# A change to a kernel

A Trainium2 kernel in Tile for eight cores. Each change is traced through the code before it is run; then its result is given, and at the end why.

## The inputs

From the reference program:

~~~python
kernel_name = 'mk_prb_d1_jaxref_r4_a04eaa'
~~~

The reference program's inputs, by name, type and shape, before any split over the cores:

~~~text
L0_attn_hidden_states: bfloat16 [4, 1024, 256]
L0_attn_Wq: bfloat16 [256, 256]
L0_attn_bq: bfloat16 [256]
L0_attn_Wk: bfloat16 [256, 256]
L0_attn_bk: bfloat16 [256]
L0_attn_Wv: bfloat16 [256, 256]
L0_attn_bv: bfloat16 [256]
L0_attn_Wo: bfloat16 [256, 256]
L0_attn_bo: bfloat16 [256]
L0_attn_emb_rel_k: bfloat16 [1, 9, 16]
L0_attn_emb_rel_v: bfloat16 [1, 9, 16]
L0_ffn_gate_w: bfloat16 [256, 8]
L0_ffn_gate_b: bfloat16 [8]
L0_ffn_w1: bfloat16 [8, 256, 1024]
L0_ffn_w3: bfloat16 [8, 256, 1024]
L0_ffn_w2: bfloat16 [8, 1024, 256]
~~~

## The kernel

This version passes the check below. Parts that the changes do not touch are left out, as marked.

~~~python
import ml_dtypes
import numpy as np
import concourse.bass as bass
import concourse.dve_ops as dve_ops
from concourse import mybir
from concourse.bass import IndirectOffsetOnAxis
from concourse.libnrt import PhysicalAddress, logical_to_physical_core_id
from concourse.replica_groups import get_dma_mask_from_physical
BF = mybir.dt.bfloat16
F32 = mybir.dt.float32
I32 = mybir.dt.int32
U32 = mybir.dt.uint32
ALU = mybir.AluOpType
AF = mybir.ActivationFunctionType
AX = mybir.AxisListType
PSUM = bass.MemoryType.PSUM
DRAM = bass.MemoryType.DRAM
ENG = mybir.EngineType
def input_shard_spec():
    return {"L0_attn_hidden_states": (("core_a", "core_b"), None, None)}
def chip_route(node, src, dst):
    ps = logical_to_physical_core_id(src, node)
    pd = logical_to_physical_core_id(dst, node)
    return get_dma_mask_from_physical(ps, pd), PhysicalAddress.from_phys(pd)
def constants():
# ... lines 26 to 31 left out
    selc = np.zeros((128, 4, 4, 16))
# ... lines 33 to 46 left out
    cf = np.concatenate([mq, np.tile(512.0 * np.arange(8), (128, 1)), hm.reshape(128, 8), np.tile(hm64, (1, 1)), np.tile(np.arange(512.0), (128, 1))], 1)
    r, c, m = np.arange(16), np.arange(16), np.arange(9)
    c9 = ((c[None, None] - r[None, :, None] + 4) % 16 == m[:, None, None]).astype(float)
    cv = np.tile(c9[:, :, None, :], (1, 1, 4, 1)).reshape(9, 1024)
# ... lines 51 to 53 left out
def kernel(tc, ins, outs):
    nc = tc.nc
    V, S, G, T, SP = nc.vector, nc.scalar, nc.gpsimd, nc.tensor, nc.sync
# ... lines 57 to 65 left out
    with ExitStack() as ctx:
        def pool(name, bufs=1, **k):
            return ctx.enter_context(tc.tile_pool(name=name, bufs=bufs, **k))
        cst = pool("cst")
        dram = pool("dram", space=DRAM)
        wk = pool("wk", bufs=2)
        pp = pool("pp", bufs=5)
        wA = pool("wA", bufs=4)
        psS = pool("psS", bufs=3, space=PSUM)
        psO = pool("psO", bufs=1, space=PSUM)
        psM = pool("psM", bufs=1, space=PSUM)
        sched = ExitStack()
        sched.enter_context(tc.manual_schedule())
        def ct(shape, dt=BF, name=None):
            return cst.tile(shape, dt, name=name)
        def mbank(shape, dt=F32, name="mb"):
            return psM.tile(shape, dt, name=name, tag="m")
        def sbank(shape, dt=F32, name="sb"):
            return psS.tile(shape, dt, name=name, tag="s")
        cb = ct([128, 948], name="cb")
        S.dma_start(out=cb[:, 0:128], in_=cb_d[:, 0:128])
        ident, bmask = cb[:, 0:128], cb[:, 128:264]
        upp, ones = cb[:, 264:392], cb[:, 392:520]
        selc = cb[:, 520:776].rearrange("p (g m) -> p g m", g=4)
# ... lines 90 to 92 left out
        wq, wk_, wv = (ct([128, 2, 256], name=n) for n in ("wq", "wk_", "wv"))
        def load_w(eng, t, nm):
            eng.dma_start(out=t[:], in_=a[nm][:, :].rearrange("(k p) f -> p k f", p=128))
# ... lines 96 to 102 left out
        cf = ct([128, 534], F32, name="cf")
        bqk = ct([128, 4], name="bqk")
        S.dma_start(out=bqk[:, 0:2], in_=a["bq"][:].rearrange("(g p) -> p g", p=128), allow_slow_non_contiguous=True)
        S.dma_start(out=cf[:, 0:22], in_=cf_d[:, 0:22])
        ek9 = ct([9, 8, 16], name="ek9")
        ekp = a["emb_rel_k"][0, :, :]
        S.dma_start(out=ek9[:], in_=bass.AP(ekp.tensor, ekp.offset, [[16, 9], [0, 8], [1, 16]]))
        c9 = ct([9, 1280], name="c9")
        S.dma_start(out=c9[:, 0:256], in_=c9_d[:, 0:256])
        load_w(S, wk_, "Wk")
        S.dma_start(out=bqk[:, 2:4], in_=a["bk"][:].rearrange("(g p) -> p g", p=128), allow_slow_non_contiguous=True)
# ... lines 114 to 125 left out
        def load_w13(e, z):
            t = wA.tile([128, 2, 1024], BF, name=("w1t", "w3t")[z])
            SP.dma_start(out=t[:], in_=a[("w1", "w3")[z]][e].rearrange("(k p) f -> p k f", p=128))
            wt[e] = wt.get(e, ()) + (t,)
        def load_w2(e):
            w2t = wA.tile([128, 8, 256], BF, name="w2t")
            SP.dma_start(out=w2t[:], in_=a["w2"][e].rearrange("(k p) f -> p k f", p=128))
            wt[e] = wt[e] + (w2t,)
# ... lines 134 to 136 left out
        rs_d = dram.tile([4, 16, 4, 512], BF, name="rs_d")
# ... lines 138 to 145 left out
        y_sb = ct([128, 2, 4, 256], name="y_sb")
# ... lines 147 to 157 left out
        hi = ct([128, 8, 256], name="hi")
        xT = ct([128, 2, 1024], name="xT")
        def stats(ks):
            for k in ks:
                V.bn_stats(out=st[:, k, :], in_=x_sb[:, k, :])
            for k in ks:
                V.bn_aggr(out=mv[:, k, :], in_=st[:, k, :])
        def rstds(k0, k1):
            S.activation(out=lnv[:, k0:k1], in_=mv[:, k0:k1, 1], func=AF.Ln, bias=epst[:])
            S.activation(out=rstd[:, k0:k1], in_=lnv[:, k0:k1], func=AF.Exp, scale=-0.5)
        def normalise(ks, eng):
            for k in ks:
                eng.tensor_scalar(out=hi[:, k, :], in0=x_sb[:, k, :], scalar1=mv[:, k, 0:1], scalar2=rstd[:, k:k + 1], op0=ALU.subtract, op1=ALU.mult)
        def transposes(ks, src, dst, bank):
            n = len(ks)
            ps = bank([128, 2, n * 128], BF, name="trp")
            for i, k in enumerate(ks):
                for d in range(2):
                    T.transpose(out=ps[:, d, i * 128:(i + 1) * 128], in_=src[:, k, d * 128:(d + 1) * 128], identity=ident)
            k0 = ks[0]
            return ps, (dst[:, :, k0 * 128:(k0 + n) * 128])
        qm = ct([128, 2, 2, 512], name="qm")
        kT = ct([128, 2, 1024], name="kT")
        bqkf = ct([128, 4], F32, name="bqkf")
        bqm = ct([128, 1], F32, name="bqm")
        def proj_q(gg, bank, act=False):
            ps = bank([128, 512], name="qps")
            for k in range(2):
                T.matmul(out=ps[:], lhsT=wq[:, k, gg * 128:(gg + 1) * 128], rhs=xT[:, k, 0:512], start=k == 0, stop=k == 1)
            for z in range(2):
                if z and act:
                    S.activation(out=qm[:, gg, z, :], in_=ps[:], func=AF.Identity, bias=bqm[:], scale=cf[:, 1:2])
                else:
                    V.tensor_scalar(out=qm[:, gg, z, :], in0=ps[:], scalar1=bqkf[:, gg:gg + 1], scalar2=cf[:, z:z + 1], op0=ALU.add, op1=ALU.mult)
        def proj_k(gg, c, bank, act):
            ps = bank([128, 512], name="kps")
            for k in range(2):
                T.matmul(out=ps[:], lhsT=wk_[:, k, gg * 128:(gg + 1) * 128], rhs=xT[:, k, c * 512:(c + 1) * 512], start=k == 0, stop=k == 1)
            dst = kT[:, gg, c * 512:(c + 1) * 512]
            if act:
                S.activation(out=dst, in_=ps[:], func=AF.Identity, bias=bqkf[:, 2 + gg:3 + gg])
            else:
                V.tensor_scalar(out=dst, in0=ps[:], scalar1=bqkf[:, 2 + gg:3 + gg], scalar2=None, op0=ALU.add)
        def proj_v(ts, bank=mbank):
            ps = bank([128, len(ts), 256], name="vps")
            for i, t in enumerate(ts):
                for k in range(2):
                    T.matmul(out=ps[:, i, :], lhsT=xT[:, k, t * 128:(t + 1) * 128], rhs=wv[:, k, :], start=(i == 0 and k == 0), stop=k == 1, skip_group_check=True)
            for i, t in enumerate(ts):
                V.tensor_tensor(out=vs[:, t, :, 0:16], in0=ps[:, i, :].rearrange("p (h d) -> p h d", d=16), in1=bvb[:].rearrange("p (h d) -> p h d", d=16), op=ALU.add)
        e2 = ct([128, 256], name="e2")
        ek = ct([128, 2, 16, 4, 16], name="ek")
        def build_ek():
            ps = mbank([128, 256], name="ekps")
            T.matmul(out=ps[:], lhsT=ek9[:].rearrange("m h d -> m (h d)"), rhs=c9[:, 0:256], start=True, stop=True)
            V.tensor_copy(out=e2[:], in_=ps[:])
        def mask_ek(z):
            for g in range(4):
                V.tensor_scalar(out=ek[:, z, :, g, :], in0=e2[:].rearrange("p (r c) -> p r c", c=16), scalar1=cf[:, 10 + 4 * z + g:11 + 4 * z + g], scalar2=None, op0=ALU.mult)
        at_t = {}
        def rel_k(hg, bank=mbank):
            gg, z = hg // 2, hg % 2
            ps = bank([64, 512], name="rsps")
            for r in range(16):
                T.matmul(out=ps[:, r::16], lhsT=ek[:, z, r].rearrange("p g c -> p (g c)"), rhs=qm[:, gg, z, r::16], start=r == 0, stop=True, skip_group_check=True)
            rs = wk.tile([64, 512], BF, name="rs_sb")
            V.tensor_copy(out=rs[:], in_=ps[:])
            SP.dma_start(out=rs_d[hg].rearrange("c g i -> g c i"), in_=rs[:])
            s = rs_d[hg]
            SP.dma_start(out=rsr[hg % 2][:, 4:2052], in_=bass.AP(s.tensor, s.offset, [[0, 8], [2048, 16], [1, 2048]]))
        def rel_mask(hg):
            R = rsr[hg % 2]
            at = wk.tile([128, 4, 4, 136], BF, name="at")
            ate = wk.tile([128, 4, 8], BF, name="ate")
            r4 = R[:, 4:2052].rearrange("p (g i) -> p g i", g=4)
            for z, sl in ((0, r4[:, :, 0:4]), (1, r4[:, :, 508:512])):
                V.tensor_tensor(out=ate[:, :, 4 * z:4 * z + 4], in0=sl, in1=emask[:, 4 * z:4 * z + 4].unsqueeze(1).to_broadcast([128, 4, 4]), op=ALU.mult)
            s = R[:, 0:136]
            V.tensor_tensor(out=at[:], in0=bass.AP(s.tensor, s.offset, [list(s.ap[0]), [512, 4], [128, 4], [1, 136]]),
                            in1=bmask.unsqueeze(1).unsqueeze(1).to_broadcast([128, 4, 4, 136]), op=ALU.mult)
            at_t[hg] = (at, ate)
# ... lines 239 to 244 left out
        V.tensor_copy(out=bqkf[:], in_=bqk[:])
        V.tensor_tensor(out=bqm[:], in0=bqkf[:, 0:1], in1=cf[:, 1:2], op=ALU.mult)
        build_ek()
        ps, dst = transposes([0, 1, 2, 3], hi, xT, sbank)
        S.activation(out=dst[:, 0], in_=ps[:, 0], func=AF.Copy)
        V.tensor_copy(out=dst[:, 1], in_=ps[:, 1])
        normalise([5, 6], G)
        normalise([7, 4], V)
        mask_ek(0)
        proj_q(0, sbank, True)
        ps, dst = transposes([4, 5, 6, 7], hi, xT, sbank)
        rel_k(0)
        S.activation(out=dst[:, 0], in_=ps[:, 0], func=AF.Copy)
        V.tensor_copy(out=dst[:, 1], in_=ps[:, 1])
        proj_k(0, 1, sbank, True)
        proj_k(0, 0, sbank, True)
        SP.dma_start(out=c9[:, 256:1280], in_=c9_d[:, 256:1280])
        ev9 = ct([9, 16], name="ev9")
        SP.dma_start(out=ev9[:], in_=a["emb_rel_v"][0, :, :])
# ... lines 264 to 271 left out
        wo = ct([128, 2, 256], name="wo")
# ... lines 273 to 277 left out
        y_d = dram.tile([4096, 256], BF, name="y_d")
        ev2 = ct([64, 256], name="ev2")
        evt = ct([64, 16, 4, 16], name="evt")
        def build_ev():
            ps = mbank([64, 256], name="evps")
            for r in range(16):
# ... lines 284 to 288 left out
        xr = ct([128, 4, 256], F32, name="xr")
        x32 = xr
        lo = ct([128, 4, 256], name="lo")
        lT = ct([128, 2, 512], name="lT")
        lg = ct([128, 4, 8], F32, name="lg")
        cw = ct([128, 4, 2], F32, name="cw")
        pm = ct([128, 4, 8], F32, name="pm")
        ixu = ct([128, 2, 4], U32, name="ixu")
# ... lines 297 to 299 left out
        posb = ct([128, 5, 8], F32, name="posb")
        def gate_lo():
            for k in range(4):
                G.tensor_scalar(out=x32[:, k, :], in0=x_sb[:, k, :], scalar1=mv[:, k, 0:1], scalar2=rstd[:, k:k + 1], op0=ALU.subtract, op1=ALU.mult)
            for k in range(4):
                G.tensor_tensor(out=lo[:, k, :], in0=x32[:, k, :], in1=hi[:, k, :], op=ALU.subtract)
        def gate_tr():
            ps, dst = transposes([0, 1, 2, 3], lo, lT, mbank)
            V.tensor_copy(out=dst, in_=ps[:])
        def gate_logits():
            lgp = mbank([128, 4, 8], name="lgp")
            for tt in range(4):
                n = 0
                for src in (xT, lT):
                    for k in range(2):
                        T.matmul(out=lgp[:, tt, :], lhsT=src[:, k, tt * 128:(tt + 1) * 128], rhs=gw[:, k, :], start=(tt == 0 and n == 0), stop=n == 3, skip_group_check=True)
                        n += 1
            V.tensor_tensor(out=lg[:], in0=lgp[:], in1=gbb[:].unsqueeze(1).to_broadcast([128, 4, 8]), op=ALU.add)
            mx = ct([128, 4, 8], F32, name="mx")
            mi = ct([128, 4, 8], U32, name="mi")
            for tt in range(4):
                V.max(out=mx[:, tt, :], in_=lg[:, tt, :])
            for tt in range(4):
                V.max_index(out=mi[:, tt, :], in_max=mx[:, tt, :], in_values=lg[:, tt, :])
            mif = ct([128, 4, 2], F32, name="mif")
            V.tensor_copy(out=mif[:], in_=mi[:, :, 0:2])
            for z in range(2):
                V.tensor_tensor(out=oh[:, z], in0=iot[:, 0:8].unsqueeze(1).to_broadcast([128, 4, 8]), in1=mif[:, :, z:z + 1].to_broadcast([128, 4, 8]), op=ALU.is_equal)
            V.tensor_tensor(out=msk[:], in0=oh[:, 0], in1=oh[:, 1], op=ALU.add)
            V.tensor_copy(out=mskb[:], in_=msk[:])
            dl = ct([128, 4], F32, name="dl")
            V.tensor_tensor(out=dl[:], in0=mx[:, :, 1], in1=mx[:, :, 0], op=ALU.subtract)
            ed = ct([128, 4], F32, name="ed")
            S.activation(out=ed[:], in_=dl[:], func=AF.Exp)
            e1 = ct([128, 4], F32, name="e1")
            def late():
                V.tensor_scalar(out=e1[:], in0=ed[:], scalar1=1.0, scalar2=None, op0=ALU.add)
                V.reciprocal(out=cw[:, :, 0], in_=e1[:])
                V.tensor_tensor(out=cw[:, :, 1], in0=cw[:, :, 0], in1=ed[:], op=ALU.mult)
            return late
        cni = ct([1, 3, 8], I32, name="cni")
        def gate_pos():
            pos = mbank([128, 5, 8], name="pos")
            for tt in range(5):
# ... lines 344 to 354 left out
            V.tensor_scalar(out=pm[:], in0=pm[:], scalar1=-1.0, scalar2=None, op0=ALU.add)
        def gate_index():
            ixf = ct([128, 2, 4], F32, name="ixf")
            tmp8 = ct([128, 2, 4, 8], F32, name="tmp8")
# ... lines 359 to 364 left out
        sr = {}
        def load_counts(nm, z):
            e, et = {"pe": (T, ENG.PE), "act": (S, ENG.Activation), "dve": (V, ENG.DVE)}[nm]
            _, vals = nc.values_load_multi_w_load_instructions(cni[0:1, z, :], engines=[et], min_val=1, max_val=512, skip_runtime_bounds_check_because="n is clamped to [1, 512] on DVE")
            for i0 in (0, 4):
                regs = [e.shape_register(z * 8 + i0 + i) for i in range(4)]
                e.move_shape(regs, [[(1, vals[i0 + i])] for i in range(4)])
                for i in range(4):
                    sr[nm, z, i0 + i] = regs[i]
        xgt = {}
        def gather(e):
            dv = sr["dve", 0, e]
            sel = wk.tile([128, 4, 512], BF, name="sel")
            for tt in range(4):
                V.tensor_scalar(out=sel[:, tt, :].shape_from_register(dv), in0=iot.shape_from_register(dv), scalar1=pm[:, tt, e:e + 1], scalar2=None, op0=ALU.is_equal)
            xg = wA.tile([128, 2, 512], BF, name="xg")
            xgt[e] = xg
            def mm():
                dp = sr["pe", 0, e]
                for k in range(2):
                    ps = mbank([128, 512], name="gps")
                    for tt in range(4):
                        T.matmul(out=ps[:].shape_from_register(dp), lhsT=hi[:, tt, k * 128:(k + 1) * 128], rhs=sel[:, tt, :].shape_from_register(dp), start=tt == 0, stop=tt == 3)
                    V.tensor_copy(out=xg[:, k, :].shape_from_register(dv), in_=ps[:].shape_from_register(dv))
            return mm
        class FFN:
            def __init__(self, e, f2):
                self.e, self.f2 = e, f2
            def fill(self):
                dp = sr["pe", 0, self.e]
                w1t, w3t = wt[self.e][:2]
                self.p2 = []
                for ft in (2 * self.f2, 2 * self.f2 + 1):
                    p2 = sbank([128, 2, 512], name="hps")
                    for z, w in enumerate((w1t, w3t)):
                        for k in range(2):
                            T.matmul(out=p2[:, z, :].shape_from_register(dp), lhsT=w[:, k, ft * 128:(ft + 1) * 128], rhs=xgt[self.e][:, k, :].shape_from_register(dp), start=k == 0, stop=k == 1)
                    self.p2.append(p2)
            def act(self):
                da, dv = sr["act", 0, self.e], sr["dve", 0, self.e]
                for i, p2 in enumerate(self.p2):
                    sl = wk.tile([128, 512], BF, name="sl")
                    S.activation(out=sl[:].shape_from_register(da), in_=p2[:, 0, :].shape_from_register(da), func=AF.Silu)
                    V.custom_op(dve_ops.TENSOR_MUL_SAT, out=hT[self.e % 4][:, 2 * self.f2 + i, :].shape_from_register(dv), in0=p2[:, 1, :].shape_from_register(dv),
                                in1=sl[:].shape_from_register(dv), s0=3.38e38, s1=-3.38e38)
            def post(self):
                pass
        def y_half(e, hf):
            h, w2t = hT[e % 4], wt[e][2]
            ps = mbank([128, 2, 256], name="yps")
            for i in range(2):
                s_ = 2 * hf + i
                z = (0, 1, 2, 2)[s_]
                for ft in range(8):
                    o_, r_ = ps[:, i, :], w2t[:, ft, :]
                    if z:
                        o_, r_ = o_.shape_from_register(sr["pe", z, e]), r_.shape_from_register(sr["pe", z, e])
                    T.matmul(out=o_, lhsT=h[:, ft, s_ * 128:(s_ + 1) * 128], rhs=r_, start=i == 0 and ft == 0, stop=ft == 7, skip_group_check=True)
                o_, i_ = y_sb[:, e % 2, s_, :], ps[:, i, :]
                if z:
                    o_, i_ = o_.shape_from_register(sr["dve", z, e]), i_.shape_from_register(sr["dve", z, e])
                V.tensor_copy(out=o_, in_=i_)
            if hf:
                if e < 4:
                    load_w2(e + 4)
                SP.dma_start(out=y_d[e * 512:(e + 1) * 512, :].rearrange("(s p) d -> p s d", p=128), in_=y_sb[:, e % 2])
        On = ct([128, 4, 256], name="On")
        rec = ct([128, 4, 4, 4], F32, name="rec")
        aT = ct([128, 2, 512], name="aT")
        O_t, pb_t, us_t = {}, {}, {}
        def win(t):
            w0, w1 = max(0, 128 * t - 4), min(512, 128 * t + 132)
            return w0, w1, w0 - (128 * t - 4)
        class Attn:
            def __init__(self, hg, t, first, last):
                self.hg, self.t, self.first, self.last = hg, t, first, last
                self.mid, self.end = [], []
            def fill(self):
                hg, t = self.hg, self.t
                gg, z = hg // 2, hg % 2
                self.S = [sbank([128, 2, 512], name="s_ps") for _ in range(2)]
                if t <= 4:
                    at, ate = at_t[hg]
                    for g in range(4):
                        bank = self.S[g // 2][:, g % 2, :]
                        if t < 4:
                            w0, w1, o = win(t)
                            T.matmul(out=bank[:, w0:w1], lhsT=ident, rhs=at[:, g, t, o:o + w1 - w0], start=True, stop=False, skip_group_check=True)
                        else:
                            T.matmul(out=bank[:, 0:4], lhsT=ident, rhs=ate[:, g, 0:4], start=True, stop=False, skip_group_check=True)
                            T.matmul(out=bank[:, 508:512], lhsT=ident, rhs=ate[:, g, 4:8], start=False, stop=False, skip_group_check=True)
                for g in range(4):
                    T.matmul(out=self.S[g // 2][:, g % 2, :], lhsT=kT[32 * g:32 * g + 32, gg, t * 128:(t + 1) * 128], rhs=qm[32 * g:32 * g + 32, gg, z, :],
                             start=t > 4, stop=True, tile_position=(32 * g, 0), skip_group_check=True)
            def act(self):
                hg, t = self.hg, self.t
                self.P = []
                if t <= 4 and hg not in pb_t:
                    pb_t[hg] = (wk.tile([128, 4, 4, 10, 16], BF, name="pb"), wk.tile([128, 4, 8], BF, name="pbe"))
                for u in range(2):
                    P = pp.tile([128, 2, 512], BF, name="P")
                    Pn = P[:].rearrange("p s (r m) -> p s m r", m=32)
                    S.activation(out=Pn, in_=self.S[u][:].rearrange("p s (m r) -> p s m r", r=16), func=AF.Exp)
                    self.P.append(P)
                    gs = slice(2 * u, 2 * u + 2)
                    E = V if u or hg == 3 else G
                    if t < 4:
                        m0, m1 = max(0, 8 * t - 1), min(32, 8 * t + 9)
                        o = m0 - (8 * t - 1)
                        n = m1 - m0
                        E.tensor_tensor(out=pb_t[hg][0][:, gs, t, o:o + n, :], in0=Pn[:, :, m0:m1, :], in1=bwide[:, o:o + n, :].unsqueeze(1).to_broadcast([128, 2, n, 16]), op=ALU.mult)
                    elif t == 4:
                        for z in range(2):
                            E.tensor_tensor(out=pb_t[hg][1][:, gs, 4 * z:4 * z + 4], in0=Pn[:, :, 31 * z, 12 * z:12 * z + 4],
                                            in1=emask[:, 4 * z:4 * z + 4].unsqueeze(1).to_broadcast([128, 2, 4]), op=ALU.mult)
            def post(self):
                hg, t = self.hg, self.t
                gg, z = hg // 2, hg % 2
                if self.first:
                    O_t[hg] = psO.tile([128, 4, 4, 17], F32, name="O", tag="o")
                O = O_t[hg]
                for u in range(2):
                    for s in range(2):
                        g = 2 * u + s
                        for tt in range(4):
                            T.matmul(out=O[:, tt, g, :], lhsT=self.P[u][:, s, tt * 128:(tt + 1) * 128], rhs=vs[:, t, 8 * gg + 2 * g + z, :],
                                     start=(self.first and g == 0 and tt == 0), stop=self.last, skip_group_check=True)
                    if u == 0:
                        for f in self.mid:
                            f()
                for f in self.end:
                    f()
                if self.last:
                    finish(hg)
        def u_mm(hg):
            ups = mbank([64, 512], name="ups")
            pb, pbe = pb_t[hg]
            n = 0
            for g in range(4):
                for t in range(4):
                    w0, w1, o = win(t)
                    T.matmul(out=ups[:, w0:w1], lhsT=selc[:, g, :], rhs=pb[:, g, t].rearrange("p m r -> p (m r)")[:, 12 + o:12 + o + w1 - w0], start=n == 0, stop=True, skip_group_check=True)
                    n += 1
                for z in range(2):
                    T.matmul(out=ups[:, 508 * z:508 * z + 4], lhsT=selc[:, g, :], rhs=pbe[:, g, 4 * z:4 * z + 4], start=False, stop=True, skip_group_check=True)
            us = wk.tile([64, 512], BF, name="us")
            V.tensor_copy(out=us[:], in_=ups[:])
            us_t[hg] = us
        def relv_mm(hg):
            O, us = O_t[hg], us_t[hg]
            for r in range(16):
                rr = r % 4
                T.matmul(out=O[32 * rr:32 * rr + 32, r // 4, :, 0:16], lhsT=us[:, r::16], rhs=evt[:, r].rearrange("p g d -> p (g d)"),
                         start=False, stop=True, tile_position=(0, 32 * rr), skip_group_check=True)
        def finish(hg):
            O = O_t[hg]
            V.reciprocal(out=rec[:, :, hg, :], in_=O[:, :, :, 16])
            V.tensor_tensor(out=On[:, :, hg * 64:hg * 64 + 64].rearrange("p t (h d) -> p t h d", d=16), in0=O[:, :, :, 0:16],
                            in1=rec[:, :, hg, :].unsqueeze(3).to_broadcast([128, 4, 4, 16]), op=ALU.mult)
        def o_transpose(gg, bank=mbank):
            ps = bank([128, 512], BF, name="ot")
            for tt in range(4):
                T.transpose(out=ps[:, tt * 128:(tt + 1) * 128], in_=On[:, tt, gg * 128:(gg + 1) * 128], identity=ident)
            V.tensor_copy(out=aT[:, gg, :].rearrange("p (m r) -> p r m", r=16), in_=ps[:].rearrange("p (r m) -> p r m", m=32))
        def wo_first():
            for k2 in range(2):
                ps = mbank([128, 2, 256], name="wops")
                for i in range(2):
                    k = 2 * k2 + i
                    T.matmul(out=ps[:, i, :], lhsT=aT[:, 0, k * 128:(k + 1) * 128], rhs=wo[:, 0, :], start=i == 0, stop=True, skip_group_check=True)
                V.tensor_tensor(out=xr[:, 2 * k2:2 * k2 + 2, :], in0=ps[:], in1=xr[:, 2 * k2:2 * k2 + 2, :], op=ALU.add)
        def xr_init():
            for k in range(4):
                G.tensor_tensor(out=xr[:, k, :], in0=x_sb[:, k, :], in1=bob[:], op=ALU.add)
        yg = ct([128, 2, 4, 256], name="yg")
        def combine_gather():
            for tt in range(4):
                for z in range(2):
                    G.indirect_dma_start(out=yg[:, z, tt, :], out_offset=None, in_=y_d[:, :], in_offset=IndirectOffsetOnAxis(ap=ixu[:, z, tt:tt + 1], axis=0))
        def combine_add():
            for tt in range(4):
                for z in range(2):
                    V.scalar_tensor_tensor(out=xr[:, tt, :], in0=yg[:, z, tt, :], scalar=cw[:, tt, z:z + 1], in1=xr[:, tt, :], op0=ALU.mult, op1=ALU.add)
        orders = [[5, 6, 4, 0, 1, 2, 3, 7]] + [list(range(8))] * 3
        steps = []
        for hg in range(4):
            for i, t in enumerate(orders[hg]):
                steps.append(Attn(hg, t, i == 0, i == 7))
        box = {}
        def put(n, *fs):
            steps[n].end.extend(fs)
        proj_v([5, 6])
        put(0, lambda: proj_v([4, 0]), gate_lo, lambda: rel_mask(0))
        put(1, lambda: proj_v([1, 2]), lambda: mask_ek(1))
        put(2, lambda: proj_v([3, 7]), lambda: rel_k(1))
        put(3, gate_tr)
        put(4, lambda: box.update(late=gate_logits()))
        put(5, gate_pos, lambda: box["late"](), build_ev)
        put(6, lambda: rel_mask(1), lambda: load_counts("dve", 0), lambda: proj_q(1, mbank))
        steps[7].mid.append(lambda: u_mm(0))
        put(7, lambda: relv_mm(0), lambda: box.update(g0=gather(0)))
        put(8, lambda: load_counts("pe", 0), lambda: box["g0"](), lambda: box.update(g1=gather(1)), xr_init)
        put(9, lambda: box["g1"](), lambda: box.update(g2=gather(2)), lambda: proj_k(1, 0, mbank, False))
        put(10, lambda: box["g2"](), lambda: box.update(g3=gather(3)), lambda: load_counts("act", 0))
        put(11, lambda: box["g3"](), lambda: rel_k(2), lambda: proj_k(1, 1, mbank, False))
        for hg in (1, 2, 3):
            put(8 * hg + 5, lambda hg=hg: u_mm(hg))
            put(8 * hg + 6, lambda hg=hg: relv_mm(hg))
        put(12, lambda: load_counts("pe", 1), lambda: load_counts("dve", 1), lambda: box.update(g=gather(4)), lambda: y_half(0, 0))
        put(13, lambda: box["g"](), lambda: load_counts("pe", 2), lambda: load_counts("dve", 2), lambda: y_half(0, 1), lambda: box.update(g=gather(5)))
        put(14, lambda: rel_mask(2), lambda: box["g"](), lambda: y_half(1, 0), lambda: box.update(g=gather(6)))
        put(15, lambda: box["g"](), lambda: y_half(1, 1), lambda: box.update(g=gather(7)))
        put(16, lambda: box["g"](), lambda: y_half(2, 0), lambda: o_transpose(0), gate_index)
        put(17, lambda: y_half(2, 1), lambda: rel_k(3), lambda: y_half(3, 0))
        put(18, wo_first, lambda: y_half(3, 1))
        for j, n in enumerate((19, 19, 20, 20, 21, 22, 23, 23)):
            put(n, lambda j=j: y_half(4 + j // 2, j % 2))
        put(20, lambda: rel_mask(3))
        put(24, combine_gather)
        put(30, combine_add)
        items = []
        for n, st_ in enumerate(steps):
            items.append(st_)
            if n in (11, 17):
                c = 0 if n == 11 else 4
                items += [FFN(e, f) for e in range(c, c + 4) for f in range(4)]
        items[0].fill()
        for i, it in enumerate(items):
            it.act()
            if i + 1 < len(items):
                items[i + 1].fill()
            it.post()
            if isinstance(it, FFN) and it.e < 4 and it.f2 == 3:
                load_w13(it.e + 4, 0)
                load_w13(it.e + 4, 1)
        mine = ct([128, 4, 256], name="mine")
        every = hall[:, 0:2].rearrange("p e f n -> p (e f n)").rearrange("p (r k d) -> p r k d", r=8, k=4)
        o_transpose(1)
        wp = sbank([128, 4, 256], name="wp")
        for k in range(4):
            T.matmul(out=wp[:, k, :], lhsT=aT[:, 1, k * 128:(k + 1) * 128], rhs=wo[:, 1, :], start=k % 2 == 0, stop=True, skip_group_check=True)
        for k2 in range(2):
            V.tensor_tensor(out=mine[:, 2 * k2:2 * k2 + 2, :], in0=wp[:, 2 * k2:2 * k2 + 2, :], in1=xr[:, 2 * k2:2 * k2 + 2, :], op=ALU.add)
        sched.close()
        of = out[:, :, :].rearrange("b l d -> (b l) d").rearrange("(r k p) d -> r p k d", r=8, p=128)
        with tc.collective(replica_groups=[list(range(8))], shared_outs=[every], sems=2) as cc:
            for arm in tc.SwitchCoreId(engines=[ENG.Pool, ENG.SP], n=256):
# ... lines 612 to 614 left out
                if rank == 0:
                    SP.dma_start(out=of[0], in_=mine[:])
                    cc.wait_entry_barrier(synchronizes=[every])
                    for k2 in range(2):
                        ks = slice(2 * k2, 2 * k2 + 2)
                        n = sum(chip_route(node, base + r, base)[0].bit_count() for r in range(1, 8))
                        cc.wait_inc(cc.sems[k2], n, acquire=[every[:, :, ks]])
                        for k in (2 * k2, 2 * k2 + 1):
                            SP.dma_start(out=of[1:8, :, k, :].rearrange("r p d -> p r d"), in_=every[:, 1:8, k])
# ... lines 624 to 629 left out
~~~

## The check

Each version is built for the chip and then run in the instruction-level simulator with its race detector on. The run must end, and the outputs must be finite and agree with the reference within bounds. A version can fail by a data race, a semaphore race, a deadlock, NaN or inf, wrong values, a read of memory that it has not written, or a refusal by the build. The simulator fills memory that was never written with NaN and refuses most reads of bytes that still belong to an earlier tile. Tile gives a tile its slot at its first write; tiles of one tag take their slots in the order in which the code first writes them, while other ready work may be reordered; a deadlock over slots is found when the kernel is built.

## Change 1, to the kernel above

~~~diff
--- before.py
+++ after.py
@@ -69,7 +69,7 @@
         cst = pool("cst")
         dram = pool("dram", space=DRAM)
         wk = pool("wk", bufs=2)
-        pp = pool("pp", bufs=5)
+        pp = pool("pp", bufs=6)
         wA = pool("wA", bufs=4)
         psS = pool("psS", bufs=3, space=PSUM)
         psO = pool("psO", bufs=1, space=PSUM)
@@ -78,8 +78,19 @@
         sched.enter_context(tc.manual_schedule())
         def ct(shape, dt=BF, name=None):
             return cst.tile(shape, dt, name=name)
+        mis = psM.tile([128, 512], F32, name="mis")
+        turn = [0]
         def mbank(shape, dt=F32, name="mb"):
-            return psM.tile(shape, dt, name=name, tag="m")
+            n = int(np.prod(shape[1:]))
+            turn[0] ^= 1
+            v = mis[0:shape[0], 256 * turn[0]:256 * turn[0] + 256]
+            if dt == BF:
+                v = v.bitcast(BF)
+            assert n <= v.shape[1], shape
+            v = v[:, 0:n]
+            if len(shape) == 3:
+                v = v.rearrange("p (a b) -> p a b", b=shape[2])
+            return v
         def sbank(shape, dt=F32, name="sb"):
             return psS.tile(shape, dt, name=name, tag="s")
         cb = ct([128, 948], name="cb")
@@ -180,24 +191,25 @@
         kT = ct([128, 2, 1024], name="kT")
         bqkf = ct([128, 4], F32, name="bqkf")
         bqm = ct([128, 1], F32, name="bqm")
-        def proj_q(gg, bank, act=False):
-            ps = bank([128, 512], name="qps")
+        def proj_q(gg, bank, act=False, c0=0, n=512):
+            ps = bank([128, n], name="qps")
+            cs = slice(c0, c0 + n)
             for k in range(2):
-                T.matmul(out=ps[:], lhsT=wq[:, k, gg * 128:(gg + 1) * 128], rhs=xT[:, k, 0:512], start=k == 0, stop=k == 1)
+                T.matmul(out=ps[:], lhsT=wq[:, k, gg * 128:(gg + 1) * 128], rhs=xT[:, k, cs], start=k == 0, stop=k == 1)
             for z in range(2):
                 if z and act:
-                    S.activation(out=qm[:, gg, z, :], in_=ps[:], func=AF.Identity, bias=bqm[:], scale=cf[:, 1:2])
+                    S.activation(out=qm[:, gg, z, cs], in_=ps[:], func=AF.Identity, bias=bqm[:], scale=cf[:, 1:2])
                 else:
-                    V.tensor_scalar(out=qm[:, gg, z, :], in0=ps[:], scalar1=bqkf[:, gg:gg + 1], scalar2=cf[:, z:z + 1], op0=ALU.add, op1=ALU.mult)
-        def proj_k(gg, c, bank, act):
-            ps = bank([128, 512], name="kps")
+                    V.tensor_scalar(out=qm[:, gg, z, cs], in0=ps[:], scalar1=bqkf[:, gg:gg + 1], scalar2=cf[:, z:z + 1], op0=ALU.add, op1=ALU.mult)
+        def proj_k(gg, bank, act, c0, n=512):
+            ps = bank([128, n], name="kps")
+            cs = slice(c0, c0 + n)
             for k in range(2):
-                T.matmul(out=ps[:], lhsT=wk_[:, k, gg * 128:(gg + 1) * 128], rhs=xT[:, k, c * 512:(c + 1) * 512], start=k == 0, stop=k == 1)
-            dst = kT[:, gg, c * 512:(c + 1) * 512]
+                T.matmul(out=ps[:], lhsT=wk_[:, k, gg * 128:(gg + 1) * 128], rhs=xT[:, k, cs], start=k == 0, stop=k == 1)
             if act:
-                S.activation(out=dst, in_=ps[:], func=AF.Identity, bias=bqkf[:, 2 + gg:3 + gg])
+                S.activation(out=kT[:, gg, cs], in_=ps[:], func=AF.Identity, bias=bqkf[:, 2 + gg:3 + gg])
             else:
-                V.tensor_scalar(out=dst, in0=ps[:], scalar1=bqkf[:, 2 + gg:3 + gg], scalar2=None, op0=ALU.add)
+                V.tensor_scalar(out=kT[:, gg, cs], in0=ps[:], scalar1=bqkf[:, 2 + gg:3 + gg], scalar2=None, op0=ALU.add)
         def proj_v(ts, bank=mbank):
             ps = bank([128, len(ts), 256], name="vps")
             for i, t in enumerate(ts):
@@ -217,11 +229,13 @@
         at_t = {}
         def rel_k(hg, bank=mbank):
             gg, z = hg // 2, hg % 2
-            ps = bank([64, 512], name="rsps")
-            for r in range(16):
-                T.matmul(out=ps[:, r::16], lhsT=ek[:, z, r].rearrange("p g c -> p (g c)"), rhs=qm[:, gg, z, r::16], start=r == 0, stop=True, skip_group_check=True)
             rs = wk.tile([64, 512], BF, name="rs_sb")
-            V.tensor_copy(out=rs[:], in_=ps[:])
+            n = 512 if bank is sbank else 256
+            for c0 in range(0, 512, n):
+                ps = bank([64, n], name="rsps")
+                for r in range(16):
+                    T.matmul(out=ps[:, r::16], lhsT=ek[:, z, r].rearrange("p g c -> p (g c)"), rhs=qm[:, gg, z, c0 + r:c0 + n:16], start=r == 0, stop=True, skip_group_check=True)
+                V.tensor_copy(out=rs[:, c0:c0 + n], in_=ps[:])
             SP.dma_start(out=rs_d[hg].rearrange("c g i -> g c i"), in_=rs[:])
             s = rs_d[hg]
             SP.dma_start(out=rsr[hg % 2][:, 4:2052], in_=bass.AP(s.tensor, s.offset, [[0, 8], [2048, 16], [1, 2048]]))
@@ -253,11 +267,11 @@
         mask_ek(0)
         proj_q(0, sbank, True)
         ps, dst = transposes([4, 5, 6, 7], hi, xT, sbank)
-        rel_k(0)
+        rel_k(0, sbank)
         S.activation(out=dst[:, 0], in_=ps[:, 0], func=AF.Copy)
         V.tensor_copy(out=dst[:, 1], in_=ps[:, 1])
-        proj_k(0, 1, sbank, True)
-        proj_k(0, 0, sbank, True)
+        proj_k(0, sbank, True, 512)
+        proj_k(0, sbank, True, 0)
         SP.dma_start(out=c9[:, 256:1280], in_=c9_d[:, 256:1280])
         ev9 = ct([9, 16], name="ev9")
         SP.dma_start(out=ev9[:], in_=a["emb_rel_v"][0, :, :])
@@ -304,8 +318,9 @@
             for k in range(4):
                 G.tensor_tensor(out=lo[:, k, :], in0=x32[:, k, :], in1=hi[:, k, :], op=ALU.subtract)
         def gate_tr():
-            ps, dst = transposes([0, 1, 2, 3], lo, lT, mbank)
-            V.tensor_copy(out=dst, in_=ps[:])
+            for h_ in range(2):
+                ps, dst = transposes([2 * h_, 2 * h_ + 1], lo, lT, mbank)
+                V.tensor_copy(out=dst, in_=ps[:])
         def gate_logits():
             lgp = mbank([128, 4, 8], name="lgp")
             for tt in range(4):
@@ -330,9 +345,9 @@
             dl = ct([128, 4], F32, name="dl")
             V.tensor_tensor(out=dl[:], in0=mx[:, :, 1], in1=mx[:, :, 0], op=ALU.subtract)
             ed = ct([128, 4], F32, name="ed")
-            S.activation(out=ed[:], in_=dl[:], func=AF.Exp)
             e1 = ct([128, 4], F32, name="e1")
             def late():
+                S.activation(out=ed[:], in_=dl[:], func=AF.Exp)
                 V.tensor_scalar(out=e1[:], in0=ed[:], scalar1=1.0, scalar2=None, op0=ALU.add)
                 V.reciprocal(out=cw[:, :, 0], in_=e1[:])
                 V.tensor_tensor(out=cw[:, :, 1], in0=cw[:, :, 0], in1=ed[:], op=ALU.mult)
@@ -371,7 +386,7 @@
                 e.move_shape(regs, [[(1, vals[i0 + i])] for i in range(4)])
                 for i in range(4):
                     sr[nm, z, i0 + i] = regs[i]
-        xgt = {}
+        xgt, selt = {}, {}
         def gather(e):
             dv = sr["dve", 0, e]
             sel = wk.tile([128, 4, 512], BF, name="sel")
@@ -379,14 +394,24 @@
                 V.tensor_scalar(out=sel[:, tt, :].shape_from_register(dv), in0=iot.shape_from_register(dv), scalar1=pm[:, tt, e:e + 1], scalar2=None, op0=ALU.is_equal)
             xg = wA.tile([128, 2, 512], BF, name="xg")
             xgt[e] = xg
-            def mm():
-                dp = sr["pe", 0, e]
+            selt[e] = sel
+        class Gather:
+            def __init__(self, e):
+                self.e = e
+            def fill(self):
+                e = self.e
+                dp, dv = sr["pe", 0, e], sr["dve", 0, e]
+                ps = sbank([128, 2, 512], name="gps")
                 for k in range(2):
-                    ps = mbank([128, 512], name="gps")
                     for tt in range(4):
-                        T.matmul(out=ps[:].shape_from_register(dp), lhsT=hi[:, tt, k * 128:(k + 1) * 128], rhs=sel[:, tt, :].shape_from_register(dp), start=tt == 0, stop=tt == 3)
-                    V.tensor_copy(out=xg[:, k, :].shape_from_register(dv), in_=ps[:].shape_from_register(dv))
-            return mm
+                        T.matmul(out=ps[:, k, :].shape_from_register(dp), lhsT=hi[:, tt, k * 128:(k + 1) * 128], rhs=selt[e][:, tt, :].shape_from_register(dp), start=tt == 0, stop=tt == 3)
+                for k in range(2):
+                    V.tensor_copy(out=xgt[e][:, k, :].shape_from_register(dv), in_=ps[:, k, :].shape_from_register(dv))
+            def act(self):
+                pass
+            def post(self, mid):
+                for f in mid:
+                    f()
         class FFN:
             def __init__(self, e, f2):
                 self.e, self.f2 = e, f2
@@ -407,24 +432,23 @@
                     S.activation(out=sl[:].shape_from_register(da), in_=p2[:, 0, :].shape_from_register(da), func=AF.Silu)
                     V.custom_op(dve_ops.TENSOR_MUL_SAT, out=hT[self.e % 4][:, 2 * self.f2 + i, :].shape_from_register(dv), in0=p2[:, 1, :].shape_from_register(dv),
                                 in1=sl[:].shape_from_register(dv), s0=3.38e38, s1=-3.38e38)
-            def post(self):
-                pass
-        def y_half(e, hf):
+            def post(self, mid):
+                for f in mid:
+                    f()
+        def y_tile(e, s_):
             h, w2t = hT[e % 4], wt[e][2]
-            ps = mbank([128, 2, 256], name="yps")
-            for i in range(2):
-                s_ = 2 * hf + i
-                z = (0, 1, 2, 2)[s_]
-                for ft in range(8):
-                    o_, r_ = ps[:, i, :], w2t[:, ft, :]
-                    if z:
-                        o_, r_ = o_.shape_from_register(sr["pe", z, e]), r_.shape_from_register(sr["pe", z, e])
-                    T.matmul(out=o_, lhsT=h[:, ft, s_ * 128:(s_ + 1) * 128], rhs=r_, start=i == 0 and ft == 0, stop=ft == 7, skip_group_check=True)
-                o_, i_ = y_sb[:, e % 2, s_, :], ps[:, i, :]
+            z = (0, 1, 2, 2)[s_]
+            ps = mbank([128, 256], name="yps")
+            for ft in range(8):
+                o_, r_ = ps[:], w2t[:, ft, :]
                 if z:
-                    o_, i_ = o_.shape_from_register(sr["dve", z, e]), i_.shape_from_register(sr["dve", z, e])
-                V.tensor_copy(out=o_, in_=i_)
-            if hf:
+                    o_, r_ = o_.shape_from_register(sr["pe", z, e]), r_.shape_from_register(sr["pe", z, e])
+                T.matmul(out=o_, lhsT=h[:, ft, s_ * 128:(s_ + 1) * 128], rhs=r_, start=ft == 0, stop=ft == 7, skip_group_check=True)
+            o_, i_ = y_sb[:, e % 2, s_, :], ps[:]
+            if z:
+                o_, i_ = o_.shape_from_register(sr["dve", z, e]), i_.shape_from_register(sr["dve", z, e])
+            V.tensor_copy(out=o_, in_=i_)
+            if s_ == 3:
                 if e < 4:
                     load_w2(e + 4)
                 SP.dma_start(out=y_d[e * 512:(e + 1) * 512, :].rearrange("(s p) d -> p s d", p=128), in_=y_sb[:, e % 2])
@@ -438,7 +462,7 @@
         class Attn:
             def __init__(self, hg, t, first, last):
                 self.hg, self.t, self.first, self.last = hg, t, first, last
-                self.mid, self.end = [], []
+                self.pre, self.mid, self.end = [], [], []
             def fill(self):
                 hg, t = self.hg, self.t
                 gg, z = hg // 2, hg % 2
@@ -477,7 +501,7 @@
                         for z in range(2):
                             E.tensor_tensor(out=pb_t[hg][1][:, gs, 4 * z:4 * z + 4], in0=Pn[:, :, 31 * z, 12 * z:12 * z + 4],
                                             in1=emask[:, 4 * z:4 * z + 4].unsqueeze(1).to_broadcast([128, 2, 4]), op=ALU.mult)
-            def post(self):
+            def post(self, mid):
                 hg, t = self.hg, self.t
                 gg, z = hg // 2, hg % 2
                 if self.first:
@@ -490,25 +514,28 @@
                             T.matmul(out=O[:, tt, g, :], lhsT=self.P[u][:, s, tt * 128:(tt + 1) * 128], rhs=vs[:, t, 8 * gg + 2 * g + z, :],
                                      start=(self.first and g == 0 and tt == 0), stop=self.last, skip_group_check=True)
                     if u == 0:
-                        for f in self.mid:
+                        for f in mid:
                             f()
-                for f in self.end:
-                    f()
                 if self.last:
+                    relv_mm(hg)
                     finish(hg)
         def u_mm(hg):
-            ups = mbank([64, 512], name="ups")
             pb, pbe = pb_t[hg]
-            n = 0
-            for g in range(4):
-                for t in range(4):
-                    w0, w1, o = win(t)
-                    T.matmul(out=ups[:, w0:w1], lhsT=selc[:, g, :], rhs=pb[:, g, t].rearrange("p m r -> p (m r)")[:, 12 + o:12 + o + w1 - w0], start=n == 0, stop=True, skip_group_check=True)
-                    n += 1
-                for z in range(2):
-                    T.matmul(out=ups[:, 508 * z:508 * z + 4], lhsT=selc[:, g, :], rhs=pbe[:, g, 4 * z:4 * z + 4], start=False, stop=True, skip_group_check=True)
             us = wk.tile([64, 512], BF, name="us")
-            V.tensor_copy(out=us[:], in_=ups[:])
+            for hf in range(2):
+                ups = mbank([64, 256], name="ups")
+                n = 0
+                for g in range(4):
+                    for t in range(4):
+                        w0, w1, o = win(t)
+                        c0, c1 = max(w0, 256 * hf), min(w1, 256 * hf + 256)
+                        if c0 >= c1:
+                            continue
+                        T.matmul(out=ups[:, c0 - 256 * hf:c1 - 256 * hf], lhsT=selc[:, g, :], rhs=pb[:, g, t].rearrange("p m r -> p (m r)")[:, 12 + o + c0 - w0:12 + o + c1 - w0],
+                                 start=n == 0, stop=True, skip_group_check=True)
+                        n += 1
+                    T.matmul(out=ups[:, 252 * hf:252 * hf + 4], lhsT=selc[:, g, :], rhs=pbe[:, g, 4 * hf:4 * hf + 4], start=False, stop=True, skip_group_check=True)
+                V.tensor_copy(out=us[:, 256 * hf:256 * hf + 256], in_=ups[:])
             us_t[hg] = us
         def relv_mm(hg):
             O, us = O_t[hg], us_t[hg]
@@ -526,77 +553,110 @@
             for tt in range(4):
                 T.transpose(out=ps[:, tt * 128:(tt + 1) * 128], in_=On[:, tt, gg * 128:(gg + 1) * 128], identity=ident)
             V.tensor_copy(out=aT[:, gg, :].rearrange("p (m r) -> p r m", r=16), in_=ps[:].rearrange("p (r m) -> p r m", m=32))
-        def wo_first():
-            for k2 in range(2):
-                ps = mbank([128, 2, 256], name="wops")
-                for i in range(2):
-                    k = 2 * k2 + i
-                    T.matmul(out=ps[:, i, :], lhsT=aT[:, 0, k * 128:(k + 1) * 128], rhs=wo[:, 0, :], start=i == 0, stop=True, skip_group_check=True)
-                V.tensor_tensor(out=xr[:, 2 * k2:2 * k2 + 2, :], in0=ps[:], in1=xr[:, 2 * k2:2 * k2 + 2, :], op=ALU.add)
+        def wo_first(k):
+            ps = mbank([128, 256], name="wops")
+            T.matmul(out=ps[:], lhsT=aT[:, 0, k * 128:(k + 1) * 128], rhs=wo[:, 0, :], start=True, stop=True, skip_group_check=True)
+            V.tensor_tensor(out=xr[:, k, :], in0=ps[:], in1=xr[:, k, :], op=ALU.add)
         def xr_init():
             for k in range(4):
                 G.tensor_tensor(out=xr[:, k, :], in0=x_sb[:, k, :], in1=bob[:], op=ALU.add)
-        yg = ct([128, 2, 4, 256], name="yg")
+        yg = [lo, lT[:].rearrange("p k (a d) -> p (k a) d", d=256)]
         def combine_gather():
             for tt in range(4):
                 for z in range(2):
-                    G.indirect_dma_start(out=yg[:, z, tt, :], out_offset=None, in_=y_d[:, :], in_offset=IndirectOffsetOnAxis(ap=ixu[:, z, tt:tt + 1], axis=0))
+                    G.indirect_dma_start(out=yg[z][:, tt, :], out_offset=None, in_=y_d[:, :], in_offset=IndirectOffsetOnAxis(ap=ixu[:, z, tt:tt + 1], axis=0))
         def combine_add():
             for tt in range(4):
                 for z in range(2):
-                    V.scalar_tensor_tensor(out=xr[:, tt, :], in0=yg[:, z, tt, :], scalar=cw[:, tt, z:z + 1], in1=xr[:, tt, :], op0=ALU.mult, op1=ALU.add)
-        orders = [[5, 6, 4, 0, 1, 2, 3, 7]] + [list(range(8))] * 3
+                    V.scalar_tensor_tensor(out=xr[:, tt, :], in0=yg[z][:, tt, :], scalar=cw[:, tt, z:z + 1], in1=xr[:, tt, :], op0=ALU.mult, op1=ALU.add)
+        orders = [[5, 6, 7, 0, 1, 2, 3, 4]] + [list(range(8))] * 3
         steps = []
         for hg in range(4):
             for i, t in enumerate(orders[hg]):
                 steps.append(Attn(hg, t, i == 0, i == 7))
         box = {}
-        def put(n, *fs):
-            steps[n].end.extend(fs)
-        proj_v([5, 6])
-        put(0, lambda: proj_v([4, 0]), gate_lo, lambda: rel_mask(0))
-        put(1, lambda: proj_v([1, 2]), lambda: mask_ek(1))
-        put(2, lambda: proj_v([3, 7]), lambda: rel_k(1))
-        put(3, gate_tr)
-        put(4, lambda: box.update(late=gate_logits()))
-        put(5, gate_pos, lambda: box["late"](), build_ev)
-        put(6, lambda: rel_mask(1), lambda: load_counts("dve", 0), lambda: proj_q(1, mbank))
-        steps[7].mid.append(lambda: u_mm(0))
-        put(7, lambda: relv_mm(0), lambda: box.update(g0=gather(0)))
-        put(8, lambda: load_counts("pe", 0), lambda: box["g0"](), lambda: box.update(g1=gather(1)), xr_init)
-        put(9, lambda: box["g1"](), lambda: box.update(g2=gather(2)), lambda: proj_k(1, 0, mbank, False))
-        put(10, lambda: box["g2"](), lambda: box.update(g3=gather(3)), lambda: load_counts("act", 0))
-        put(11, lambda: box["g3"](), lambda: rel_k(2), lambda: proj_k(1, 1, mbank, False))
+        fl = {}
+        def put(n, where, f, *args):
+            fl.setdefault((n, where), []).append(lambda: f(*args))
+        gate_lo()
+        proj_v([5])
+        proj_v([6])
+        for n, where, t in ((0, "mid", 7), (0, "end", 0), (1, "mid", 1), (1, "end", 2), (2, "mid", 3), (2, "end", 4)):
+            put(n, where, proj_v, [t])
+        put(0, "end", mask_ek, 1)
+        put(1, "end", rel_mask, 0)
+        put(2, "end", rel_k, 1)
+        put(3, "mid", gate_tr)
+        put(4, "mid", lambda: box.update(late=gate_logits()))
+        put(5, "mid", build_ev)
+        put(5, "end", gate_pos)
+        put(6, "pre", proj_q, 1, mbank, False, 0, 256)
+        put(6, "mid", proj_q, 1, mbank, False, 256, 256)
+        put(6, "end", rel_mask, 1)
+        put(6, "end", lambda: box["late"]())
+        put(6, "end", load_counts, "dve", 0)
+        put(7, "mid", proj_k, 1, mbank, False, 0, 256)
+        put(7, "end", proj_k, 1, mbank, False, 256, 256)
+        put(8, "pre", u_mm, 0)
+        put(8, "end", load_counts, "pe", 0)
+        put(9, "pre", proj_k, 1, mbank, False, 512, 256)
+        put(9, "mid", proj_k, 1, mbank, False, 768, 256)
+        put(9, "end", xr_init)
+        for e in range(4):
+            put(8 + e, "end", gather, e)
+            put(16 + e, "end", gather, 4 + e)
+        put(10, "mid", rel_k, 2)
+        put(10, "end", load_counts, "act", 0)
+        put(11, "mid", load_counts, "pe", 1)
+        put(11, "end", load_counts, "dve", 1)
         for hg in (1, 2, 3):
-            put(8 * hg + 5, lambda hg=hg: u_mm(hg))
-            put(8 * hg + 6, lambda hg=hg: relv_mm(hg))
-        put(12, lambda: load_counts("pe", 1), lambda: load_counts("dve", 1), lambda: box.update(g=gather(4)), lambda: y_half(0, 0))
-        put(13, lambda: box["g"](), lambda: load_counts("pe", 2), lambda: load_counts("dve", 2), lambda: y_half(0, 1), lambda: box.update(g=gather(5)))
-        put(14, lambda: rel_mask(2), lambda: box["g"](), lambda: y_half(1, 0), lambda: box.update(g=gather(6)))
-        put(15, lambda: box["g"](), lambda: y_half(1, 1), lambda: box.update(g=gather(7)))
-        put(16, lambda: box["g"](), lambda: y_half(2, 0), lambda: o_transpose(0), gate_index)
-        put(17, lambda: y_half(2, 1), lambda: rel_k(3), lambda: y_half(3, 0))
-        put(18, wo_first, lambda: y_half(3, 1))
-        for j, n in enumerate((19, 19, 20, 20, 21, 22, 23, 23)):
-            put(n, lambda j=j: y_half(4 + j // 2, j % 2))
-        put(20, lambda: rel_mask(3))
-        put(24, combine_gather)
-        put(30, combine_add)
+            put(8 * hg + 6, "pre", u_mm, hg)
+        put(12, "pre", load_counts, "pe", 2)
+        put(12, "pre", load_counts, "dve", 2)
+        put(14, "end", rel_mask, 2)
+        put(17, "pre", o_transpose, 0)
+        for k in range(4):
+            put(18 + k // 2, ("pre", "end")[k % 2], wo_first, k)
+        put(16, "pre", rel_k, 3)
+        put(20, "end", rel_mask, 3)
+        for j in range(32):
+            e, s_ = j // 4, j % 4
+            n, w = (12 + j // 2, ("mid", "end")[j % 2]) if e < 4 else (20 + (j - 16) // 3, ("pre", "mid", "end")[(j - 16) % 3])
+            put(n, w, y_tile, e, s_)
+        put(19, "end", gate_index)
+        put(25, "end", combine_gather)
+        put(31, "end", combine_add)
         items = []
         for n, st_ in enumerate(steps):
-            items.append(st_)
-            if n in (11, 17):
+            items.append((n, st_))
+            if n in (11, 19):
                 c = 0 if n == 11 else 4
-                items += [FFN(e, f) for e in range(c, c + 4) for f in range(4)]
-        items[0].fill()
-        for i, it in enumerate(items):
+                items += [(None, Gather(e)) for e in (c, c + 1)]
+                for e in range(c, c + 4):
+                    items += [(None, FFN(e, f)) for f in range(4)]
+                    if e < c + 2:
+                        items.append((None, Gather(e + 2)))
+        items[0][1].fill()
+        prev = None
+        for i, (n, it) in enumerate(items):
             it.act()
             if i + 1 < len(items):
-                items[i + 1].fill()
-            it.post()
+                items[i + 1][1].fill()
+            for f in fl.get((n, "pre"), ()):
+                f()
+            mid = fl.get((n, "mid"), ())
+            if prev is not None:
+                prev.post(mid)
+            else:
+                for f in mid:
+                    f()
+            for f in fl.get((n, "end"), ()):
+                f()
+            prev = it
             if isinstance(it, FFN) and it.e < 4 and it.f2 == 3:
                 load_w13(it.e + 4, 0)
                 load_w13(it.e + 4, 1)
+        prev.post(())
         mine = ct([128, 4, 256], name="mine")
         every = hall[:, 0:2].rearrange("p e f n -> p (e f n)").rearrange("p (r k d) -> p r k d", r=8, k=4)
         o_transpose(1)
~~~

### Trace

1. The hunks in order.
 - `pp` goes from 5 to 6 slots.
 - `mbank` becomes a view of one PSUM tile `mis` (one bank), alternating halves of 256 fp32.
 - `proj_q`, `proj_k`, `rel_k`, `gate_tr`, `u_mm`, `wo_first` are cut to 256 columns; `y_half` becomes `y_tile`.
 - The `Exp` of `ed` moves into `late`.
 - `gather` only writes `sel`; the matmuls move to class `Gather`, which uses `sbank`.
 - `post` runs one item later; `relv_mm` moves into the last post.
 - `yg` aliases `lo` and `lT`.
 - `orders[0]` and all placements change; Gather items precede the FFN blocks, the second block now after step 19.

2. PSUM space. `psS` has 3 slots of `[128, 2, 512]` fp32, 4096 bytes or 2 banks each, so 6. `psO` has 1, `mis` 1. Total 8 of 8 banks, which fits.

3. `mbank` shapes. `proj_v([t])` asks 1×256, `gate_tr` 2×256 BF on a bitcast half of 512 bf16, `o_transpose` 512 BF, `gate_pos` 40, `ups` 256. All meet the assert. The lines of `build_ev` are partly left out; its 256 columns fit.

4. Do two groups in one bank spoil each other's written bits? The Trainium skill's PSUM page says `first_mm` clears bits over the bank's written quadrants, not data. Each group's matmuls are emitted together on PE before the next group's, and matmuls complete in program order, so a cleared bit only meets a finished group. Closed.

5. PE writes one half while VectorE reads the other: a collision? The same page says any two engines on one bank × quadrant collide. Both halves belong to one tensor `mis`, and Tile serialises same-bank pairs of two engines within a tensor. So there is no collision, but each `mis` matmul waits for VectorE's evacuation of the previous view, the other half included. That edge matters below.

6. `u_mm` by hand. hf=0: t=0 gives 0:132, t=1 gives 124:256, t=2 window 252:388 gives 252:256. hf=1: t=1 window 124:260 gives 256:260, shifted to 0:4, with start. The edge goes to columns 0 (hf=0) and 252 (hf=1, absolute 508). The `pb` offset 12+o+c0−w0 keeps the mapping. Correct.

7. Order of producers. `rel_mask(0)` at (1, end) precedes step 3's fill in item 2. `rel_mask(1)` at (6, end) precedes step 8's fill in item 7. `u_mm(0)` at (8, pre) precedes the post of step 7 in item 8, which calls `relv_mm(0)`. Step 7 is t=4, so `pbe` exists. `O` for the next group is first written after `finish`. These close.

8. `yg` aliases: `lo` and `lT` are last read at `gate_tr` and `gate_logits` (items 3, 4); the gather is at (25, end), after `y_tile(7, 3)` at (25, pre). `xr_init` at item 9 follows `gate_lo`, which runs before the items. Closed.

9. `pp`: the P tiles of steps i and i−1 are live, at most 4 before release, under 6. `psS`: Attn uses two, Gather one, each freed by work emitted before the fill that reuses it.

10. `sel` slots. `sel = wk.tile([128, 4, 512], BF, name="sel")` comes from `wk` with `bufs=2`. Its reader is now `rhs=selt[e][:, tt, :]` in `Gather.fill`. First block: `gather(0..3)` at the ends of items 8, 9, 10, 11; `Gather(0)` is filled in item 11. sel0 and sel1 take the two slots. sel2 at (10, end) needs sel0 released, and sel0's reader is emitted later, in item 11. VectorE stops at sel2.

11. Can PE still reach Gather(0) then? After `gather(2)` in (10, end) comes only `load_counts("act", 0)`. Item 11 begins with act (ScalarE exps, GpSimd and VectorE products), then `Gather(0).fill`. Its PSUM slot is freed by step 10's exps; no PE work between needs VectorE after sel2. The wait resolves. sel3 at (11, end) needs sel1; `Gather(1).fill` comes in the next item, with only the post of step 10 and register loads on PE before or around it. This also resolves if engines advance independently.

12. Second block: `gather(4..7)` at the ends of items 16 to 19; `Gather(4)` is filled in item 19. sel4 and sel5 take the slots of sel2 and sel3, already consumed. sel6 at (18, end) needs sel4, read only by `Gather(4).fill`.

13. What lies between on PE? The lists for (18, end) follow the put order: `gather(6)` first (the `for e in range(4)` loop), then `wo_first(1)` (k=1: 18+0, "end"), then `y_tile(3, 1)` (j=13: n=12+6=18, "end"). 
 Correction: k=1 gives `18 + 1 // 2` = 18, so the place is right.

14. Follow it. VectorE queue: sel6 writes (waiting for sel4's slot), then the `wo_first(1)` add, then the copy of `y_tile(3, 1)`. PE queue: the `wo_first(1)` matmul into `mis`, the `y_tile(3, 1)` matmuls into the other half, then item 19's `Gather(4)` matmuls. By step 5 the `y_tile(3, 1)` matmul waits for the VectorE add of `wo_first(1)`, which reads the same bank. That add stands behind sel6 on VectorE. sel6 waits for `Gather(4)`, which stands behind `y_tile(3, 1)` on PE. The cycle closes.

15. Does anything open it? Only moving the add ahead of sel6, or Gather(4) ahead of `y_tile(3, 1)`. `sched` holds `tc.manual_schedule()` until `sched.close()`, so the code's order is presumably the order per engine; if the builder reorders other ready work there, the cycle could be avoided. The cycle is repeated at (19, end): `gather(7)` needs sel5, read by `Gather(5)`, emitted after `wo_first(3)` and `y_tile(3, 3)`.

16. Remaining places. `hT` of block one is read by `y_tile(3, 3)` at (19, end), before FFN(4, 0) acts. `load_w2(e + 4)` follows `load_w13(e + 4)`. `sr["dve", 2]` is loaded at (12, pre), before its first use in item 13. `xg` has 4 slots and its old readers are done. No wrong values appear.

17. Weighing: the data flow reads sound. The one structural fault is `sel` with two slots while the gathers run up to three ahead, coupled with the single `mis` bank that ties PE to VectorE. The forecast is a deadlock over the slot of `sel`, found at build; doubt remains only about reordering under the manual schedule.

Verdict before the run: it deadlocks (chance of passing: 22 in 100).

### Result

The version deadlocked.

~~~text
concourse.bass_interp.DeadlockException: Deadlock detected!
Tile w2t_2032 (needed by I-2033, InstDMACopy from kernel.py::143) is waiting for a slot of tag 'w2t' (without tag= or offset=, a tile's tag is its name) of pool 'wA' (bufs=4); all of that tag's slots are held by w2t_1595, w2t_1730, w2t_1908, w2t_301.
Tile sel_1954 (needed by I-1955, InstTensorScalarPtr from kernel.py::394) is waiting for a slot of tag 'sel' (without tag= or offset=, a tile's tag is its name) of pool 'wk' (bufs=2); all of that tag's slots are held by sel_1831, sel_1893.
If the tiles on a line above must be live at the same time, raise bufs= for their tag or give some of them another tag.
Core 0, ins I-1956, InstTensorScalarPtr from kernel.py::394 deadlocked waiting for instruction I-1955, InstTensorScalarPtr from kernel.py::394 to start in instruction I-1956
Core 0, ins I-1957, InstTensorScalarPtr from kernel.py::394 deadlocked waiting for instruction I-1956, InstTensorScalarPtr from kernel.py::394 to start in instruction I-1957
Core 0, ins I-1961, InstTensorTensor from kernel.py::559 deadlocked waiting for instruction I-1958, InstTensorScalarPtr from kernel.py::394 to start in instruction I-1961
Core 0, ins I-1962, InstMatmult from kernel.py::446 deadlocked waiting for instruction I-1961, InstTensorTensor from kernel.py::559 to complete in instruction I-1962
Core 0, ins I-1963, InstMatmult from kernel.py::446 deadlocked waiting for instruction I-1961, InstTensorTensor from kernel.py::559 to complete in instruction I-1963
Core 0, ins I-1963, InstMatmult from kernel.py::446 deadlocked waiting for instruction I-1962, InstMatmult from kernel.py::446 to start in instruction I-1963
Core 0, ins I-1964, InstMatmult from kernel.py::446 deadlocked waiting for instruction I-1963, InstMatmult from kernel.py::446 to start in instruction I-1964
Core 0, ins I-1965, InstMatmult from kernels/kernel
~~~

## Trying a fix

Steps 12 to 14 found this fault. `sel_1954`, needed by I-1955, lacks a slot while `sel_1831` and `sel_1893` hold both. I-1961 is the add of `wo_first(1)`, and I-1962 is the `y_tile(3, 1)` matmul behind it. A repair must emit each `sel` reader before its slot's next write.

~~~diff
--- before.py
+++ after.py
@@ -408,4 +408,6 @@
                 for k in range(2):
                     V.tensor_copy(out=xgt[e][:, k, :].shape_from_register(dv), in_=ps[:, k, :].shape_from_register(dv))
+                if e % 4 < 2:
+                    gather(e + 2)
             def act(self):
                 pass
@@ -603,5 +605,5 @@
         put(9, "mid", proj_k, 1, mbank, False, 768, 256)
         put(9, "end", xr_init)
-        for e in range(4):
+        for e in range(2):
             put(8 + e, "end", gather, e)
             put(16 + e, "end", gather, 4 + e)
~~~

Each block now writes two `sel` tiles ahead; the other two follow the matmuls of `Gather(e)` that free their slots. Every slot wait then points to work emitted earlier, in both blocks, and `bufs=2` stays, so no space is added. The `w2t_2032` wait should clear once `y_tile(3, 3)` can run. The remaining risk is a fault in the reshaped PSUM views or the `yg` aliases that this deadlock hid; the recount finds none. Chance of passing: 85 in 100.

The patched version passed the check.

The run confirms that `Gather(e)`'s matmuls, followed by `gather(e + 2)`, break the cycle; the patched version was not run on a chip. The patch cures the fault. "A repair must emit" is too strong: moving `wo_first(1)` and `y_tile(3, 1)` behind `Gather(4).fill`, with the like for step 19, would also open the cycle by the code's order, though no such version was run. Given up is the early writing of four masks; no run shows that the first block needed its part of the patch.

## Why change 1 failed

The rule is from the check above: a tile takes its slot at its first write, so when all of its tag's slots are held, an earlier holder must be released first. Under the manual schedule, a write may stand before the code of that release, as in the first block, only if nothing that the release needs stands behind the write. The kernel before the change called each mask's matmuls, such as `box["g"]()`, before the next `gather`.

On a chip. The build stops while the instructions are being ordered, so no program exists and nothing reaches a chip.

The trace in hindsight. The forecast of a deadlock was right. Step 14 decided it, resting on step 5's edge between the halves of `mis` and step 12's slot count. Step 1 is too broad in three places: not all placements change, since `rel_k(1)`, `rel_mask(1)` and `rel_mask(2)`, among others, stay at the ends of steps 2, 6 and 14; only two Gather items precede each FFN block, since `Gather(e + 2)` follows the FFN items of expert `e`, and the `sbank` calls of `proj_q`, `proj_k` and `rel_k` keep 512 columns. Step 15's doubt about reordering under `manual_schedule` is settled: the cycle closed. Step 11's resolving of the first block agrees with the message, whose held `sel` tiles are those of experts 4 and 5. Step 15's second cycle, `gather(7)` against `Gather(5)`, was not run as a separate fault; the patched version does not have it, since `gather(7)` there follows `Gather(5)`'s matmuls. Step 3 left `build_ev` partly open, and the result does not turn on it.

To carry over. When a change moves the reader of a rotating tile behind later producers of the same tag, count the producers issued before the first reader against `bufs`, then check whether work behind the blocked write, here the evacuation of a shared PSUM bank, holds back that reader.
